# A change to a kernel

A Trainium2 kernel in raw Bass. Each change is traced through the code before it is run; then its result is given, and at the end why.

## The inputs

From the reference program:

~~~python
kernel_name = 'mk_conv_attn_hybrid_d4_conv_nhwc128_c0e06e'
~~~

The reference program's inputs, by name, type and shape:

~~~text
x: float32 [4, 64, 64, 128]
L0_conv_w_qkv: float32 [128, 384]
L0_conv_b_qkv: float32 [384]
L0_conv_w_dw: float32 [384, 1, 3, 3]
L0_conv_b_dw: float32 [384]
L0_conv_pconv_off_w: float32 [4, 32, 32, 3, 3]
L0_conv_w_off: float32 [4, 18, 128]
L0_conv_b_off: float32 [4, 18]
L0_conv_pconv_mask_w: float32 [32, 32, 3, 3]
L0_conv_w_mask: float32 [9, 128]
L0_conv_b_mask: float32 [9]
L0_conv_w_proj: float32 [128, 128]
L0_conv_b_proj: float32 [128]
L1_conv_w_qkv: float32 [128, 384]
L1_conv_w_out: float32 [128, 128]
L1_conv_b_out: float32 [128]
L1_conv_ln_scale: float32 [128]
L2_attn_Wq: float32 [128, 128]
L2_attn_bq: float32 [128]
L2_attn_Wk: float32 [128, 128]
L2_attn_bk: float32 [128]
L2_attn_Wv: float32 [128, 128]
L2_attn_bv: float32 [128]
L2_ffn_gate_w: float32 [64, 128]
L2_ffn_gate_b: float32 [64]
L2_ffn_weight1: float32 [64, 129, 512]
L2_ffn_weight2: float32 [64, 513, 128]
L3_attn_W: float32 [384, 128]
L3_attn_b: float32 [384]
L3_ffn_sigma: float32 [16]
L3_ffn_phi: float32 [4096, 16]
L3_ffn_M_u: float32 [4, 3, 128, 128]
L3_ffn_M_phi_plus: float32 [4, 16, 128, 128]
L3_ffn_M_phi_minus: float32 [4, 16, 128, 128]
L3_ffn_log_weights: float32 [4]
L3_ffn_gumbel: float32 [4]
~~~

## The kernel

This version passes the check below. Parts that the changes do not touch are left out, as marked.

~~~python
from contextlib import ExitStack
import numpy as np
import concourse.bass as bass
from concourse import mybir
F32 = mybir.dt.float32
F32R = mybir.dt.float32r
U32 = mybir.dt.uint32
I32 = mybir.dt.int32
ALU = mybir.AluOpType
ACT = mybir.ActivationFunctionType
AX = mybir.AxisListType.X
P = 128
BATCH, H, W, C = 4, 64, 64, 128
N = H * W
NT = N // P
GROUPS, HC, TAPS = 4, 32, 9
# ... lines 17 to 20 left out
PH = H + 2
# ... lines 22 to 24 left out
META = QUERY + C
SIZES = 4
FILTERS, LAGS = 16, 3
CH = 64
FREQ = 64
# ... lines 30 to 45 left out
    def sb(self, name, shape, dt=F32):
        return self.ctx.enter_context(self.nc.sbuf_tensor(f"{self.name}_{name}", shape, dt))
    def psum(self, name, shape):
        return self.ctx.enter_context(self.nc.psum_tensor(f"{self.name}_{name}", shape, F32))
    def sem(self, name):
        self.sems.append(self.nc.alloc_semaphore(f"{self.name}_{name}"))
        return self.sems[-1]
class Chain:
    def __init__(self, eng, sem, gate, base=0):
        self.eng, self.sem, self.gate, self.base, self.n = eng, sem, gate, base, 0
# ... lines 56 to 59 left out
def hold(eng, sem, value, gate):
    eng.wait_ge(sem, value)
    if not isinstance(value, int):
        eng.sem_inc(gate, 1)
# ... lines 64 to 69 left out
def token_norm(dve, step, gate, src, dst, stats, mv, ve, root, scratch, eps, s_var, s_std, round_):
# ... lines 71 to 77 left out
    dve.sem_inc(s_var, 1)
# ... lines 79 to 83 left out
def first_layers(nc, A, x, x_chan, records, meta, mid, mid_chan, out):
    AHEAD = 4
# ... lines 86 to 89 left out
    with ExitStack() as ctx:
        st = Stage(nc, ctx, "l01")
# ... lines 92 to 98 left out
        k_img, q_img = area[:, R1:R1 + N], area[:, R2:R2 + N]
        pads = [area[:, R3 + i * PH * PH:R3 + (i + 1) * PH * PH].rearrange("p (a b) -> p a b", b=PH) for i in range(3)]
# ... lines 101 to 128 left out
        row = [st.sb(f"row{i}", [P, META]) for i in range(AHEAD)]
# ... lines 130 to 181 left out
        s_first = st.sem("first")
# ... lines 183 to 191 left out
        a_var = st.sem("a_var")
        a_std = st.sem("a_std")
        a_bias = st.sem("a_bias")
        a_norm = st.sem("a_norm")
        a_dw = st.sem("a_dw")
        a_shift = st.sem("a_shift")
        a_form = st.sem("a_form")
        a_eff = st.sem("a_eff")
        a_blk = st.sem("a_blk")
        a_diag = st.sem("a_diag")
        a_qtop = st.sem("a_qtop")
        a_point = st.sem("a_point")
# ... lines 204 to 209 left out
        s_row = [st.sem(f"row{i}") for i in range(AHEAD)]
# ... lines 211 to 249 left out
        TOP, BOTTOM = (0, H // 2), (H // 2, H)
# ... lines 251 to 284 left out
        def after(jobs, kind, at=NG - 1):
# ... lines 286 to 303 left out
                pass
        block = ctx.enter_context(nc.Block())
        SHIFTS = ((0, 0, H), (1, 0, H), (2, 0, H))
        Y = H // 2 - 1
        SHIFTS_TOP = ((0, 0, Y), (1, 0, Y), (2, 0, Y))
        SHIFTS_ACT, SHIFTS_SP = ((0, Y, H), (2, Y, H - Y // 2)), ((1, Y, H), (2, H - Y // 2, H))
        def shift(eng, pieces):
            image = q_img[0:HC, :].rearrange("p (a b) -> p a b", b=W)
            for j, y0, y1 in pieces:
                lost = max(0, j - 1)
                eng.dma_start(pads[0][HC * j:HC * j + HC, 1 + y0:1 + y1, 1 - j + lost:1 - j + W], image[:, y0:y1, lost:W]).then_inc(a_shift, 16)
        def window(f, g, t):
            return pads[f][:, 8 * g + t // 3:8 * g + t // 3 + 8, t % 3:t % 3 + W]
        @block.sync
        def _(sp):
            def batch(dram, b):
                return dram[b:b + 1, :, :].rearrange("o (t p) c -> (o p) t c", p=P)
            def points(b):
                for slot in range(PG):
                    if slot == 0:
# ... lines 324 to 330 left out
                        sp.dma_start(wq_s[:, :], A["l0_w_qkv"]).then_inc(a_x, 16)
                        if b == 0:
                            sp.dma_start(wt_s, A["l0_pconv_off"]).then_inc(a_x, 16)
                            sp.dma_start(wt_m, A["l0_pconv_mask"]).then_inc(a_x, 16)
                    if b == 2 and slot in (1, 2, 3):
                        keep(1, slot)
                    if slot == 13:
# ... lines 338 to 342 left out
                        sp.wait_ge(a_dw, b * 3 + 1)
# ... lines 344 to 356 left out
            def keep(b, part, rows=(0, H)):
                half, dy = part // 2, part % 2
                kept = kv_t if b else kv_t0
                y0, y1 = rows
# ... lines 361 to 365 left out
            def linear(b):
                for slot in range(LG):
                    if slot == 0:
# ... lines 369 to 377 left out
                        sp.dma_start(w_s, A["l1_w_qkv"].rearrange("c (f d) -> c f d", d=C)).then_inc(l_chan_in, 16)
                        if b + 2 >= BATCH:
                            sp.wait_ge(l_fin, b)
                        sp.dma_start(wo_s, A["l1_w_out"]).then_inc(l_rest_in, 16)
                        sp.dma_start(ls_s, bcast(A["l1_ln_scale"], P)).then_inc(l_rest_in, 16)
                        sp.dma_start(bl_s, A["l1_b_out"].broadcast_to([P, C])).then_inc(l_rest_in, 16)
# ... lines 384 to 392 left out
            first = points(0)
# ... lines 394 to 396 left out
            sp.dma_start(wd_s[:, :, :], A["l0_w_dw"].rearrange("(f p) k -> p f k", p=P)).then_inc(s_first, 16)
            for dst, src in ((id_s, A["ident"]), (cx_s, A["cx"]), (base_s, A["base"]), (cy_s, A["cy"]), (ct_s, A["ctile"])):
                sp.dma_start(dst[:, :], src).then_inc(s_const, 16)
            sp.dma_start(bo_s[:, 0:2 * GT], bcast(A["l0_b_off"], P)).then_inc(s_const, 16)
            sp.dma_start(bo_s[:, 2 * GT:OFFS], bcast(A["l0_b_mask"], P)).then_inc(s_const, 16)
            sp.wait_ge(s_zero, 5)
            for g in range(GROUPS):
                sp.dma_start(wa_s[HC * g:HC * g + HC, 18 * g:18 * g + 18], A["l0_w_off"][0:HC, g, :]).then_inc(s_const, 16)
            sp.dma_start(wc_s[HC:P, 0:2 * GT].rearrange("p (g k) -> p g k", g=GROUPS), A["l0_w_off"][HC:P, :, :]).then_inc(s_const, 16)
            sp.dma_start(wc_s[HC:P, 2 * GT:OFFS], A["l0_w_mask"][HC:P, :]).then_inc(s_const, 16)
            sp.dma_start(wm_s[:, 2 * GT:OFFS], A["l0_w_mask"][0:HC, :]).then_inc(s_const, 16)
            sp.dma_start(wo0_s[:, :], A["l0_w_proj"]).then_inc(s_const, 16)
            sp.dma_start(bo0_s[:, :], A["l0_b_proj"].broadcast_to([P, C])).then_inc(s_const, 16)
# ... lines 410 to 420 left out
            side = sides(points, linear)
            for t in range(TILES + 3):
                if t < TILES:
# ... lines 424 to 433 left out
                    if t >= AHEAD:
                        sp.dma_start(row[s][:, :], meta[t // NT, t % NT, :, :]).then_inc(s_row[s], 16)
# ... lines 436 to 476 left out
        def _(pe):
            pe.wait_ge(s_first, FIRSTS)
            def points(b):
                done_act, done_offs, pj = acted(b), b * NG, plan(b)
                for slot in range(PG):
                    if slot == 8 and b == 0:
                        pe.wait_ge(s_const, CONSTS)
                        pe.wait_ge(s_zero, 5)
                        for dy in range(3):
                            o = effect[:, OFFS * dy:OFFS * dy + OFFS]
                            pe.matmul(o, wt_s[:, dy, :], wa_s[:, :], start=True, stop=False)
                            mm = pe.matmul(o, wt_m[:, dy, :], wm_s[:, :], start=False, stop=True)
                        mm.then_inc(a_form, 1)
# ... lines 490 to 493 left out
                    if slot == 5:
                        pe.wait_ge(a_nm, b + 1)
                        for i in range(3):
                            mm = pe.matmul(ps_s[:, 2 + i:3 + i], wq_s[:, i * P:i * P + P], sc[:, 3:4], start=True, stop=True)
                        mm.then_inc(a_bias, 1)
                    for n, (kind, at, own) in enumerate(pj):
# ... lines 500 to 514 left out
                        if kind == "vf":
                            if at == 0:
                                pe.wait_ge(a_diag, TAPS)
                            pe.wait_ge(a_act, 2 * NG if at == NG - 1 else NG + at + 2)
                            for t in range(TAPS):
                                last = pe.matmul(bank[:, :], taps[t], window(2, at, t), start=t == 0, stop=t == TAPS - 1)
                        if kind == "qt":
                            if at == 0 and b == 0:
                                pe.wait_ge(a_qtop, 1)
                            if at == int(b == 0):
                                pe.wait_ge(a_dw, b * 3 + 1)
                            for t in range(4):
                                i = 4 * at + t
                                last = pe.transpose(bank[:, t * P:t * P + P], q_img[:, i * P:i * P + P], id_s[:, :])
                        if kind == "offc":
                            if at == 0 and b == 0:
                                pe.wait_ge(a_shift, 48)
                                pe.wait_ge(a_eff, 1)
                            if at == int(b == 0):
                                pe.wait_ge(a_shift, b * 48 + 112)
                            o = bank[0:OFFS, :]
                            for dy in range(3):
                                pe.matmul(o, we_s[:, dy, :], pads[0][0:3 * HC, 8 * at + dy:8 * at + dy + 8, 0:W], start=dy == 0, stop=False)
                            last = pe.matmul(o, wc_s[:, :], q_img[:, at * 512:at * 512 + 512], start=False, stop=True)
                        if kind == "offs":
                            pe.wait_ge(a_act, done_act + taken(pj, after(pj, "offc", at)))
# ... lines 541 to 545 left out
            def linear(b):
                for slot in range(LG):
# ... lines 548 to 550 left out
                    if 22 <= slot < 30:
                        if slot == 22:
                            pe.wait_ge(l_act, b * LJ + FIRST["qt"])
                        for t in range(NT // 8 * (slot - 22), NT // 8 * (slot - 21)):
                            mm = pe.matmul(ps_c[:, 0:P], qv[:, t, 1, :], k_t[:, t, :], start=t == 0, stop=t == NT - 1)
                        if slot == 29:
                            mm.then_inc(l_ctx, 1)
# ... lines 558 to 603 left out
            side = sides(points, linear)
# ... lines 605 to 614 left out
        def _(act):
            def points(b):
                pj = plan(b)
                for slot in range(PG):
                    if slot == 4:
                        act.wait_ge(a_var, b + 1)
                        act.activation(sc[:, 2:3], sc[:, 4:5], ACT.Sqrt).then_inc(a_std, 1)
                    if slot == 8 and b == 0:
                        act.wait_ge(a_form, 1)
                        act.activation(we_s[:, :, :].rearrange("p d k -> p (d k)"), effect, ACT.Copy).then_inc(a_eff, 1)
                    if slot == 15 and b == 0:
# ... lines 626 to 635 stand in the diff
                        act.activation(off[:, t0:NT, 2 * GT:OFFS], off[:, t0:NT, 2 * GT:OFFS], ACT.Sigmoid).then_inc(a_sig, 1)
                    for n, (kind, at, own) in enumerate(pj):
                        if own + 2 * int(b >= 1) != slot or kind == "offs":
                            continue
# ... lines 640 to 711 left out
            def turned(t):
# ... lines 713 to 722 left out
            side = sides(points, linear)
# ... lines 724 to 739 left out
        def _(dve):
            dve.wait_ge(s_first, FIRSTS)
            step_a = Chain(dve, a_dve, s_gate[2])
# ... lines 743 to 752 left out
            def variance(chain, gsum, var, b):
# ... lines 754 to 758 left out
                dve.sem_inc(var, 1)
# ... lines 760 to 763 left out
            def filtered_whole(f, dst, rows=(0, H), t0=0, t1=TAPS):
                y0, y1 = rows
                to = dst.rearrange("p (a b) -> p a b", b=W)[:, y0:y1, :]
                for t in range(t0, t1):
                    win = pads[f][:, t // 3 + y0:t // 3 + y1, t % 3:t % 3 + W]
                    if t == 0:
                        step_a(dve.tensor_scalar(to, win, wd_s[:, f, 0:1], bd_s[:, f:f + 1], ALU.mult, ALU.add))
                    else:
                        step_a(dve.scalar_tensor_tensor(to, win, wd_s[:, f, t:t + 1], to, ALU.mult, ALU.add))
# ... lines 773 to 778 left out
            def points(b):
                pj = plan(b)
                img = (q_img, k_img, v_img if b else v_img0)
                def finished(f):
                    if f == 0:
                        step_a(margin(0, H))
                    dve.sem_inc(a_dw, 1)
# ... lines 786 to 788 left out
                def margin(y0, y1):
                    return dve.memset(pads[0][2 * HC:3 * HC, 1 + y0:1 + y1, W - 1], 0.0)
# ... lines 791 to 804 left out
                def located(part, t0, t1, work, rows, weights):
                    n, at = t1 - t0, slice(t0, t1)
                    py, px, level, above, y0, x0 = work
                    lower, upper = level, above
                    wgt = weights.rearrange("p t (k c) -> p t k c", c=CORNERS)
                    if part == 0:
# ... lines 811 to 813 left out
                        dve.sem_inc(a_point, 1)
# ... lines 815 to 832 left out
                for slot in range(PG):
# ... lines 834 to 837 left out
                    if slot == 4:
# ... lines 839 to 845 left out
                        step_a(ins)
# ... lines 847 to 849 left out
                    if slot == 7 and b == 0:
                        dve.wait_ge(a_act, NG)
                        filtered_whole(1, k_img)
                        blocks_of(1)
                        dve.wait_ge(a_act, 3 * NG + NG // 2)
# ... lines 855 to 863 stand in the diff
                        for part in range(5):
                            located(part, 0, AHEAD, early[0:6], early[6], early_w)
                        dve.wait_ge(a_act, taken(pj, after(pj, "qt", 0)))
                        for t in range(AHEAD):
# ... lines 868 to 876 stand in the diff
                                continue
                            if f == 0:
                                dve.wait_ge(a_act, acted(b) + min(NG, g + 2))
# ... lines 880 to 899 left out
                    if slot == 34:
                        dve.sem_inc(a_meta, 1)
                    yield
            def linear(b):
# ... lines 904 to 907 left out
                for slot in range(LG):
# ... lines 909 to 914 left out
                    if slot == 11:
# ... lines 916 to 918 left out
                        dve.sem_inc(l_kmax, 1)
# ... lines 920 to 922 left out
                    if slot == 20:
                        step_l(dve.tensor_tensor(q, q, hm.unsqueeze(3).broadcast_to(per), ALU.subtract))
                        dve.sem_inc(l_qmax, 1)
# ... lines 926 to 930 left out
                    if slot == 24:
                        step_l(dve.tensor_tensor(q, q, hs.unsqueeze(3).broadcast_to(per), ALU.mult))
                        dve.sem_inc(l_qdone, 1)
                    if slot == 31:
# ... lines 935 to 940 left out
                        dve.sem_inc(l_blk, 1)
# ... lines 942 to 952 left out
                    if slot == 45:
# ... lines 954 to 957 left out
                        dve.sem_inc(l_lvar, 1)
                        step_l(dve.tensor_copy(ls_p, ls_s))
                    if slot == 46:
# ... lines 961 to 967 left out
                        dve.sem_inc(l_fin, 1)
# ... lines 969 to 985 left out
            side = sides(points, linear)
# ... lines 987 to 1033 left out
def gate_layer(nc, x, wq_t, wk, wv, bq, bk, bv, gate_t, gate_b, ident, toks, picks, pooled):
    with ExitStack() as ctx:
        st = Stage(nc, ctx, "l2a")
# ... lines 1037 to 1067 left out
        s_x = [st.sem(f"x{b}") for b in range(BATCH)]
# ... lines 1069 to 1085 left out
        def first(b):
# ... lines 1087 to 1091 left out
        def turned(pair):
# ... lines 1093 to 1116 left out
        def _(pe):
            pe.wait_ge(s_const, 10 * 16)
            for n, (kind, b, g, _) in enumerate(jobs):
# ... lines 1120 to 1156 left out
                if kind == "pt" and g == NG - 1:
# ... lines 1158 to 1160 left out
                    for h in range(2):
                        for t in range(NT):
                            mm = pe.matmul(ps_t[:, 64 * h:64 * h + 64], unit[:, h, t, :], rest[:, t * P + 64 * h:t * P + 64 * h + 64],
# ... lines 1164 to 1289 left out
def expert_layer(nc, toks, pick, pooled, w1, b1, w2, b2, ident, out):
    with ExitStack() as ctx:
        st = Stage(nc, ctx, "l2b")
# ... lines 1293 to 1357 left out
        def _(pe):
            pe.wait_ge(s_const, 48)
            pe.wait_ge(s_pad, 3)
            def hidden(q):
# ... lines 1362 to 1367 left out
                for j in range(4):
                    mm = pe.matmul(ps_h[q % 2][32 * j:32 * j + 32, :], pool_s[:, 4 * q + j, :], w1_s[r][:, j, :],
                                   start=False, stop=True, tile_position=(0, 32 * j))
                mm.then_inc(s_h, 1)
            def turn(q):
# ... lines 1373 to 1375 left out
                for k in range(HCH):
                    mm = pe.transpose(ps_t[q % 2][:, k * P:k * P + P], act_h[q % 2][:, k, :], id_s[:, :])
                mm.then_inc(s_t, 1)
            def answer(q):
# ... lines 1380 to 1386 left out
                for k in range(HCH):
                    for j in range(4):
                        mm = pe.matmul(ps_o[q % 2][32 * j:32 * j + 32, :], act_t[q % 2][:, k, 32 * j:32 * j + 32], w2_s[r][:, j, k, :],
# ... lines 1390 to 1399 left out
            for pair in range(BATCH // 2):
                for g in range(JOBS):
# ... lines 1402 to 1404 left out
                    for t in range(2):
                        i = 2 * g + t
                        mm = pe.matmul(ps[n % 4][:, t * 2 * C:t * 2 * C + 2 * C], pick[:, pair, i * P:i * P + P],
# ... lines 1408 to 1421 left out
        def _(dve):
# ... lines 1423 to 1427 left out
            def copy(q):
                dve.wait_ge(s_t, q + 1)
                if q >= 2:
                    dve.wait_ge(s_o, q - 1)
                dve.tensor_copy(act_t[q % 2][:, :, :].rearrange("p k m -> p (k m)"), ps_t[q % 2][:, :]).then_inc(s_tc, 1)
# ... lines 1433 to 1448 left out
        st = Stage(nc, ctx, "l3c")
# ... lines 1450 to 1466 left out
        gate = st.gates()[0]
# ... lines 1468 to 1515 left out
def causal_attention_layer(nc, x, w_t, b_qk, b_v, causal, ident, tile_mask, mats_u, m_plus, m_minus, wgt, sg, mats, resid, normal, phi, dft_x, phi_hat, x_hat):
    V1 = C + 1
    with ExitStack() as ctx:
        st = Stage(nc, ctx, "l3a")
# ... lines 1520 to 1528 left out
        PIECE = 1024
        HALF = CH * C // 2
        dx = st.sb("dx", [P, P])
        xin = [st.sb(f"xin{i}", [P, PIECE]) for i in range(2)]
# ... lines 1533 to 1553 left out
        s_first = st.sem("first")
        s_piece = [st.sem(f"piece{i}") for i in range(2)]
        s_mixed = st.sem("mixed")
        s_x = [st.sem(f"x{i}") for i in range(2)]
# ... lines 1558 to 1607 left out
        def _(sp):
# ... lines 1609 to 1615 left out
            def pieces(b, two):
                image = normal[b, :, :].rearrange("(c s) d -> c (s d)", s=CH)
# ... lines 1618 to 1645 left out
        def _(pool):
            PARTS = [(sign, k) for sign in range(2) for k in range(0, FILTERS, KS)]
            pieces = [(i, sign, k) for i in range(1, SIZES) for sign, k in PARTS]
# ... lines 1649 to 1743 left out
        def _(act):
# ... lines 1745 to 1752 left out
            for n, (kind, b, g, who) in enumerate(jobs):
# ... lines 1754 to 1792 left out
                if kind == "phi" and g == 1:
                    act.wait_ge(s_act, taken(n, "act"))
                    act.dma_start(phi_hat, xout[0][:, :]).then_inc(s_hat[0], 16)
                if kind == "f" and c == 1:
                    act.wait_ge(s_act, taken(n, "act"))
                    at = HALF * h + PIECE * i
                    act.dma_start(x_hat[b, :, at:at + PIECE], xout[m % 3][:, :]).then_inc(s_hat[m % 3], 16)
# ... lines 1800 to 1802 left out
        def _(dve):
# ... lines 1804 to 1809 left out
            def one(b):
                dve.wait_ge(s_x[b % 2], 32 * (b // 2 + 1))
                token_norm(dve, step, s_gate[3], toks[b % 2], fresh, lst, lmv, lve[:, :], lrt[:, :], lsc[:, :], 1e-5, s_var, s_std, ROUND["one", b])
                dve.sem_inc(s_one, 1)
            def two(b):
                token_norm(dve, step, s_gate[3], toks[b % 2], unit, lst, lmv, lve[:, :], lrt[:, :], lsc[:, :], 1e-5, s_var, s_std, ROUND["two", b])
                dve.sem_inc(s_two, 1)
            def low(kind, b):
# ... lines 1818 to 1820 left out
                dve.sem_inc(s_low, 1)
            def joined(kind, b):
# ... lines 1823 to 1825 left out
                dve.sem_inc(s_elu, 1)
            def values(b):
                for g in range(NG):
# ... lines 1829 to 1832 left out
                    dve.sem_inc(s_v, 1)
            def masked(b):
                for g in range(NG):
# ... lines 1836 to 1839 left out
                    dve.sem_inc(s_v, 1)
            def states(b):
                for n, (kind, of, g, who) in enumerate(jobs):
                    if kind == "s" and of == b:
# ... lines 1844 to 1850 left out
                        dve.sem_inc(s_v, 1)
# ... lines 1852 to 1858 left out
            def lagged(b):
                tok = toks[b % 2]
                for g in range(NG):
# ... lines 1862 to 1866 left out
                    dve.sem_inc(s_v, 1)
                    step(dve.tensor_tensor(tok[:, four, :], tok[:, four, :], part[:, :, :], ALU.add))
                dve.sem_inc(s_res, 1)
# ... lines 1870 to 1872 left out
            for b in range(BATCH):
# ... lines 1874 to 1881 left out
                two(b)
                if b + 1 < BATCH:
                    low("q", b + 1)
# ... lines 1885 to 1891 stand in the diff
        mix = [st.sb(f"mix{i}", [P, CH, P, 2]) for i in range(2)]
        ms = st.sb("ms", [P, 4 * SETS, P])
        own = st.sb("xs", [P, 2, CH, 32])
        xs = [own, mats.rearrange("p a k e -> p (a k e)").rearrange("p (a m c) -> p a m c", a=2, c=32)]
# ... lines 1896 to 1902 stand in the diff
        yr = [st.sb(f"yr{i}", [P, 4, C]) for i in range(2)]
        yin = [st.sb(f"yin{i}", [P, BATCH, C]) for i in range(2)]
        yo = [st.sb(f"yo{i}", [P, BATCH, C]) for i in range(2)]
# ... lines 1906 to 1909 left out
        ps_m = st.psum("psm", [P, 512])
# ... lines 1911 to 1916 left out
        s_x = [st.sem(f"x{i}") for i in range(2)]
# ... lines 1918 to 1923 left out
        s_psic = st.sem("psic")
# ... lines 1925 to 1927 left out
        s_xt = st.sem("xt")
        s_xc = st.sem("xc")
# ... lines 1930 to 1932 left out
        s_invc = st.sem("invc")
# ... lines 1934 to 1938 left out
        class Turn:
            def __init__(self, i, s):
                self.i, self.s, self.n = i, s, 2 * i + s
            def has(self, k):
                return not isinstance(self.n, int) or 0 <= self.n + k < FREQ
            def pair(self, k):
                return self.i + (self.s + k) // 2
            def side(self, k):
                return (self.s + k) % 2
            def row(self, k):
                w = self.n + k
                return slice(w, w + 1) if isinstance(w, int) else bass.ds(w, 1)
# ... lines 1951 to 1959 left out
        def _(sp):
            gate = s_gate[0]
            sp.dma_start(id_s[:, :], ident).then_inc(s_const, 16)
            sp.dma_start(lag[:, :, :], lag_in).then_inc(s_const, 16)
            for ri in range(2):
                sp.dma_start(fil[CH * ri:CH * ri + CH, :, :], phi_hat[ri, :, :, :].rearrange("w s k -> s w k")).then_inc(s_const, 16)
            def load_phi(t, k):
                if t.has(k):
                    if t.has(k - 2):
                        hold(sp, s_psi, t.n + k - 1, gate)
                    sp.dma_start(tp[t.side(k)][:, :], dft_phi[t.row(k), :, :].rearrange("o p c -> (o p) c")).then_inc(s_tp[t.side(k)], 16)
            def load_x(t, k):
# ... lines 1972 to 1981 stand in the diff
                    hold(sp, s_yc, t.n + k + 1, gate)
                    at = y_raw[t.row(k), :, :, :]
                    sp.dma_start(at.rearrange("o c p e -> (o p) c e"), yr[s][:, :, :]).then_inc(s_raw[s], 16)
                    if t.has(k - 2):
                        hold(sp, s_inv, t.n + k - 1, gate)
                    sp.dma_start(to[s][:, :], dft_out[t.row(k), :, :].rearrange("o p c -> (o p) c")).then_inc(s_back[s], 16)
                    hold(sp, s_raw[s], 16 * t.pair(k) + 16, gate)
                    for ri in range(2):
                        sp.dma_start(yin[s][CH * ri:CH * ri + CH, :, :], at.rearrange("o c (g b r) e -> (o c g) b r e", b=BATCH, r=2)[:, :, ri, :]
# ... lines 1991 to 2005 left out
            for s in range(2):
                sp.wait_ge(s_out[s], 32 * (FREQ // 2))
        @block.gpsimd
        def _(pool):
# ... lines 2010 to 2012 left out
            pool.memset(xs[1], 0.0).then_inc(s_zero, 1)
            pool.wait_ge(s_const, CONSTS)
            pool.wait_ge(s_zero, 2)
            def body(t):
                if t.has(2):
# ... lines 2018 to 2020 left out
                    pool.tensor_copy(f, fil[:, t.row(2), :].broadcast_to([P, 8, FILTERS])).then_inc(s_four, 1)
# ... lines 2022 to 2025 left out
        def _(pe):
# ... lines 2027 to 2029 left out
            for i in range(4 * SETS):
# ... lines 2031 to 2033 left out
                for g in range(4):
                    e = 16 * (i // 4) + 4 * g + i % 4
                    mm = pe.matmul(bank[32 * g:32 * g + 32, i % 4 * P:i % 4 * P + P], joint[:, :, e], id_s[:, :], start=True, stop=True,
                                   tile_position=(0, 32 * g))
                if i % 4 == 3:
                    mm.then_inc(s_turn, 1)
# ... lines 2040 to 2042 left out
            def fill(t, q):
# ... lines 2044 to 2046 left out
                if q == 0 and t.has(-1):
                    hold(pe, s_seta, 2 * SETS * t.n, gate)
                    hold(pe, s_setd, 2 * SETS * t.n, gate)
                if q >= 1:
                    hold(pe, s_seta, 2 * SETS * t.n + 2 * q - 1, gate)
                    hold(pe, s_setd, 2 * SETS * t.n + 2 * q - 1, gate)
                for i in range(4):
                    for g in range(4):
                        bank = ps[(2 * q + g // 2) % 3][:, g % 2, :]
# ... lines 2056 to 2077 stand in the diff
                hold(pe, s_back[s], 48 * t.pair(-3) + 48, gate)
                if t.has(1):
                    hold(pe, s_psic, t.n + 2, gate)
# ... lines 2081 to 2103 stand in the diff
            def body(t):
# ... lines 2105 to 2118 stand in the diff
        def _(act):
            gate = s_gate[3]
            for j in range(0, 8, 2):
                act.wait_ge(s_turn, j + 1)
                act.activation(ms[:, 4 * j:4 * j + 4, :].rearrange("p i d -> p (i d)"), ps[j // 2 % 3][:, 0, :], ACT.Copy).then_inc(s_msa, 1)
            def keep(t, q):
                hold(act, s_fill, SETS * t.n + q + 1, gate)
# ... lines 2126 to 2129 left out
            def body(t):
# ... lines 2131 to 2139 left out
                if t.has(-3):
# ... lines 2141 to 2144 left out
                    act.activation(yo[s][:, :, :].rearrange("p b c -> p (b c)"), ps_m[:, :], ACT.Copy).then_inc(s_invc, 1)
# ... lines 2146 to 2150 left out
        def _(dve):
            gate = s_gate[4]
            dve.tensor_tensor(joint[:, 0:FILTERS, :], mats[:, 0, :, :], mats[:, 1, :, :], ALU.add).then_inc(s_mat, 1)
            dve.tensor_tensor(joint[:, FILTERS:2 * FILTERS, :], mats[:, 0, :, :], mats[:, 1, :, :], ALU.subtract).then_inc(s_mat, 1)
            for j in range(1, 8, 2):
                dve.wait_ge(s_turn, j + 1)
                dve.tensor_copy(ms[:, 4 * j:4 * j + 4, :].rearrange("p i d -> p (i d)"), ps[j // 2 % 3][:, 1, :]).then_inc(s_msd, 1)
            def keep(t, q):
                hold(dve, s_fill, SETS * t.n + q + 1, gate)
                for h in range(2):
# ... lines 2161 to 2180 stand in the diff
                    dve.tensor_copy(psi[t.side(1)][:, :], ps_m[:, 0:P]).then_inc(s_psic, 1)
# ... lines 2182 to 2189 stand in the diff
        st = Stage(nc, ctx, "l3r")
        PIECES = 4
        JOBS = BATCH // 2 * PIECES
        RING = 6
        COLS = CH * C // PIECES
# ... lines 2195 to 2197 left out
        dy = st.sb("dy", [P, CH])
# ... lines 2199 to 2211 left out
        def _(sp):
            sp.dma_start(dy[:, :], dft_y).then_inc(s_const, 16)
            for n in range(JOBS):
                pair, cols = at(n)
# ... lines 2216 to 2218 left out
                for h in range(2):
                    image = y_hat[2 * pair + h:2 * pair + h + 1, :, :, :, :].rearrange("b a w s d -> (b a w) (s d)")
                    sp.dma_start(yin[r][h][:, :], image[:, cols]).then_inc(s_in[r], 16)
                sp.dma_start(tok[r][:, :], chunks(resid, pair)[:, cols]).then_inc(s_in[r], 16)
        @block.tensor
        def _(pe):
            pe.wait_ge(s_const, 16)
            for n in range(JOBS):
                r = n % RING
                pe.wait_ge(s_in[r], 48 * (n // RING + 1))
                for g in range(NX):
# ... lines 2230 to 2232 left out
                    for h in range(2):
                        mm = pe.matmul(ps[m % 8][CH * h:CH * h + CH, :], dy[:, :], yin[r][h][:, g * 512:g * 512 + 512], start=True, stop=True)
                    mm.then_inc(s_job, 1)
# ... lines 2236 to 2242 left out
        def _(act):
            for n in range(JOBS):
                pair, cols = at(n)
                act.wait_ge(s_add, (n + 1) * NX)
                act.dma_start(chunks(out, pair)[:, cols], tok[n % RING][:, :]).then_inc(s_out[n % RING], 16)
            for r in range(RING):
                act.wait_ge(s_out[r], 16 * (1 + int(r + RING < JOBS)))
def host_constants():
    p = np.arange(P)
    ident = np.eye(P, dtype=np.float32)
# ... lines 2253 to 2255 left out
    by = ((k // 3 - 1)[None, :] * dil[:, None]).reshape(-1)
# ... lines 2257 to 2270 left out
    dft_x = np.concatenate([item0(cos, one), item0(-sin, alt)], 1)[:CH]
    dft_y = np.concatenate([item0(2 * cos, one), item0(-2 * sin, alt)], 1)[:CH].T / (2 * FREQ)
# ... lines 2273 to 2275 left out
    turn = 2 * np.pi * ((f[:, None, :] * s[None, :, None]) % (2 * N)) / (2 * N)
    co, si, none = np.cos(turn), np.sin(turn), np.zeros((FREQ, CH, CH))
    into = np.stack([np.stack([co, -si], -1), np.stack([si, co], -1)], 1)
    back = np.stack([np.stack([co, si], -1), np.stack([-si, co], -1)], 1) / CH
    first, last = slice(0, CH // 2), slice(CH // 2, CH)
    into[0, 1, :, first], into[0, 0, :, last] = 0, 0
    into[0, 1, :, last, 0], into[0, 1, :, last, 1] = co[0][:, last], -si[0][:, last]
    into[0, 0, :, 0, 1] = (-1.0) ** s
    back[0] *= 2
# ... lines 2285 to 2297 stand in the diff
    a = {n: np.asarray(i["L0_conv_" + n]) for n in ("w_qkv", "b_qkv", "w_dw", "b_dw", "pconv_off_w", "w_off", "b_off", "pconv_mask_w", "w_mask", "b_mask", "w_proj", "b_proj")}
    x_chan = np.asarray(i["x"]).reshape(BATCH, N, C).transpose(0, 2, 1)
    return dict(
        x_chan=x_chan, l0_w_qkv=a["w_qkv"], l0_b_qkv=a["b_qkv"].reshape(3, P).T, l0_w_dw=a["w_dw"].reshape(3 * C, TAPS), l0_b_dw=a["b_dw"].reshape(3, P).T,
        l0_pconv_off=a["pconv_off_w"].transpose(0, 1, 3, 4, 2).reshape(GROUPS * HC, 3, 3 * HC),
        l0_pconv_mask=a["pconv_mask_w"].transpose(0, 2, 3, 1).reshape(HC, 3, 3 * HC),
        l0_w_off=a["w_off"].transpose(2, 0, 1), l0_b_off=a["b_off"].reshape(-1),
        l0_w_mask=a["w_mask"].T, l0_b_mask=a["b_mask"], l0_w_proj=a["w_proj"], l0_b_proj=a["b_proj"].reshape(1, C))
def layers01(nc, x, mid, out, A):
# ... lines 2307 to 2311 left out
    return dict(l1_w_qkv=i["L1_conv_w_qkv"], l1_w_out=i["L1_conv_w_out"], l1_b_out=np.asarray(i["L1_conv_b_out"]).reshape(1, C),
                l1_ln_scale=i["L1_conv_ln_scale"])
# ... lines 2314 to 2323 left out
        st = Stage(nc, ctx, "l2")
# ... lines 2325 to 2338 left out
def layer3(nc, x, out, A):
    resid = nc.dram_tensor("l3_resid", (BATCH, N, C), F32).ap()
    normal = nc.dram_tensor("l3_normal", (BATCH, N, C), F32).ap()
    phi_hat = nc.dram_tensor("l3_phi_hat", (2, FREQ, CH, FILTERS), F32).ap()
    x_hat = nc.dram_tensor("l3_x_hat", (BATCH, 2, FREQ, CH, C), F32).ap()
    y_raw = nc.dram_tensor("l3_y_raw", (FREQ, 4, P, C), F32).ap()
    y_hat = nc.dram_tensor("l3_y_hat", (BATCH, 2, FREQ, CH, C), F32).ap()
    with ExitStack() as ctx:
        st = Stage(nc, ctx, "l3")
        mats = st.sb("mats", [P, 2, FILTERS, C])
# ... lines 2349 to 2352 left out
        chunk_mask = st.sb("chunk_mask", [P, 1])
        choose_candidate(nc, A["l3_log_weights"], A["l3_gumbel"], A["l3_sigma"], A["l3_m_u"],
                         A["tile_in"], A["chunk_in"], wgt, sg, mats_u, tile_mask, chunk_mask)
# ... lines 2356 to 2362 stand in the diff
    layers01(nc, A["x"], x1, x2, A)
    layer2(nc, x2, x3, A)
    layer3(nc, x3, out, A)
def kernel(**inputs):
    import concourse.bacc as bacc
    from concourse.bass_utils import run_bass_kernel_spmd
    arrays = dict(x=np.asarray(inputs["x"]).reshape(BATCH, N, C), **l0_arrays(inputs), **l1_arrays(inputs), **l2_arrays(inputs),
# ... lines 2370 to 2372 left out
    A = {n: nc.dram_tensor(n, a.shape, mybir.dt.from_np(a.dtype), kind="ExternalInput").ap() for n, a in arrays.items()}
# ... lines 2374 to 2377 left out
~~~

## The check

Each version is built for the chip and then run in the instruction-level simulator with its race detector on. The run must end, and the outputs must be finite and agree with the reference within bounds. A version can fail by a data race, a semaphore race, a deadlock, NaN or inf, wrong values, a read of memory that it has not written, or a refusal by the build. The simulator fills memory that was never written with NaN and refuses most reads of bytes that still belong to an earlier tile. The race detector takes semaphore waits and drains, with what follows from them, as order. Queue order serves between TensorE's matmuls and transposes, except in the row-tile case below; on another engine it does not order a compute instruction's write after an earlier compute instruction's read, whatever the distance. It also counts as data races, when nothing orders them, two engines on one PSUM bank and 32-partition quadrant, reads included; two matmuls from different row tiles of one tiling mode into one bank and quadrant; and two Pool instructions in which different Q7 cores both read or both write the same 16 partitions, the cores being counted from each operand's start partition. A wait on an engine's compute instruction covers its earlier compute instructions. Most reads of SBUF or PSUM bytes last written under another tensor's name are refused, padding included.

## Change 1, to the kernel above

~~~diff
--- before.py
+++ after.py
@@ -626,10 +626,10 @@
                         act.wait_ge(a_qtop, 1)
                         shift(act, SHIFTS_TOP)
                     if slot == 18 and b == 0:
+                        act.wait_ge(a_dw, 1)
+                        shift(act, SHIFTS_ACT)
                         act.wait_ge(a_point, 1)
                         act.activation(off[:, 0:AHEAD, 2 * GT:OFFS], off[:, 0:AHEAD, 2 * GT:OFFS], ACT.Sigmoid).then_inc(a_sig, 1)
-                        act.wait_ge(a_dw, 1)
-                        shift(act, SHIFTS_ACT)
                     if slot == 32:
                         t0 = 0 if b else AHEAD
                         act.wait_ge(a_point, signed(b, NT))
@@ -855,9 +855,12 @@
                         blocks_of(2, TOP)
                         filtered_whole(0, q_img, TOP)
                         margin(0, Y).then_inc(a_qtop, 1)
+                        filtered_whole(0, q_img, BOTTOM, 0, 3)
                         dve.wait_ge(a_act, 4 * NG)
                         blocks_of(2, BOTTOM)
-                        filtered_whole(0, q_img, BOTTOM, 0, 3)
+                        filtered_whole(0, q_img, BOTTOM, 3, TAPS)
+                        step_a(margin(Y, H))
+                        dve.sem_inc(a_dw, 3)
                         dve.wait_ge(s_const, CONSTS)
                         shifts(0)
                         dve.wait_ge(a_offs, 1)
@@ -868,9 +871,6 @@
                             dve.tensor_copy(row[t][:, GT:QUERY], early_w[:, t, :])
                             step_a(dve.tensor_copy(row[t][:, 0:GT].bitcast(U32), early[6].bitcast(U32)[:, t, :]))
                             dve.sem_inc(s_row[t], 16)
-                        filtered_whole(0, q_img, BOTTOM, 3, TAPS)
-                        step_a(margin(Y, H))
-                        dve.sem_inc(a_dw, 3)
                     for f, slots in ((0, (8, 9, 9, 10, 10, 11, 11, 12)), (1, range(14, 22)), (2, (26, 27, 28, 29, 30, 32, 34, 35))):
                         for g in range(NG):
                             if b == 0 or slots[g] != slot:
@@ -1885,7 +1885,7 @@
                 lagged(b)
                 if b + 1 < BATCH:
                     joined("q", b + 1)
-def spectral_products(nc, x_hat, phi_hat, mats, ident, dft_phi, dft_out, lag_in, y_raw, y_hat):
+def spectral_products(nc, x_hat, phi_hat, mats, ident, dft_phi, dft_in, dft_out, lag_in, y_raw, y_hat):
     with ExitStack() as ctx:
         st = Stage(nc, ctx, "l3p")
         SETS = 8
@@ -1896,7 +1896,7 @@
         fil = st.sb("fil", [P, FREQ, FILTERS])
         four = [st.sb(f"four{i}", [P, 8, FILTERS]) for i in range(2)]
         tp = [st.sb(f"tp{i}", [P, P]) for i in range(2)]
-        ti = [st.sb(f"ti{i}", [P, P]) for i in range(2)]
+        ti = [st.sb(f"ti{i}", [P, 2 * P]) for i in range(2)]
         to = [st.sb(f"to{i}", [P, P]) for i in range(2)]
         xin = [st.sb(f"xin{i}", [P, BATCH, C]) for i in range(2)]
         psi = [st.sb(f"psi{i}", [P, P]) for i in range(2)]
@@ -1972,10 +1972,10 @@
                 if t.has(k):
                     s = t.side(k)
                     if t.has(k - 2):
-                        hold(sp, s_xt, t.n + k - 1, gate)
+                        hold(sp, s_xt, 2 * (t.n + k - 1), gate)
                     for ri in range(2):
                         sp.dma_start(xin[s][CH * ri:CH * ri + CH, :, :], x_hat[:, ri, t.row(k), :, :].rearrange("b o s d -> (o s) b d")).then_inc(s_x[s], 16)
-                    sp.dma_start(ti[s][:, :], dft_phi[t.row(k), :, :].rearrange("o p c -> (o p) c")).then_inc(s_x[s], 16)
+                    sp.dma_start(ti[s][:, :], dft_in[t.row(k), :, :].rearrange("o p c -> (o p) c")).then_inc(s_x[s], 16)
             def turn_round(t, k):
                 if t.has(k):
                     s = t.side(k)
@@ -2056,22 +2056,22 @@
                         mm = pe.matmul(bank.rearrange("p (x c e) -> p x c e", x=2, e=2)[:, i // 2, :, i % 2], ms[32 * g:32 * g + 32, 4 * q + i, :],
                                        psi[s][32 * g:32 * g + 32, :], start=True, stop=True, tile_position=(32 * g, 0))
                 mm.then_inc(s_fill, 1)
-            def apply(t, parts):
+            def apply(t, c, parts=range(4)):
                 s = t.side(-1)
-                if parts[0] == 0:
+                if c == 0:
                     hold(pe, s_seta, 2 * SETS * t.n, gate)
                     hold(pe, s_setd, 2 * SETS * t.n, gate)
-                    hold(pe, s_xc, t.n, gate)
+                    hold(pe, s_xc, 2 * t.n, gate)
                     if t.has(-2):
                         hold(pe, s_yc, t.n - 1, gate)
-                for c, r in (divmod(n, 4) for n in parts):
+                for r in parts:
                     for kind in range(2):
                         flat = xs[s][:, kind, :, :].rearrange("p m c -> p (m c)")
                         for g in range(4):
                             m = 16 * c + 4 * g + r
                             mm = pe.matmul(ps_y[32 * g:32 * g + 32, c, :], flat[:, 32 * m - 8 * r:32 * m - 8 * r + 32], mix[s][:, :, 2 * m + kind, :],
                                            start=r == 0 and kind == 0, stop=r == 3 and kind == 1, tile_position=(0, 32 * g))
-                if parts[-1] == 15:
+                if c == 3 and r == 3:
                     mm.then_inc(s_y, 1)
             def invert(t):
                 s = t.side(-3)
@@ -2081,23 +2081,25 @@
                 if not t.has(0) and t.has(-4):
                     hold(pe, s_invc, t.n - 3, gate)
                 pe.matmul(ps_m[:, :], to[s][:, :], yin[s][:, :, :].rearrange("p b c -> p (b c)"), start=True, stop=True).then_inc(s_inv, 1)
-            def image(t):
+            def image(t, half):
                 s = t.side(0)
-                hold(pe, s_x[s], 48 * t.pair(0) + 48, gate)
-                if t.has(-3):
-                    hold(pe, s_invc, t.n - 2, gate)
+                if half == 0:
+                    hold(pe, s_x[s], 48 * t.pair(0) + 48, gate)
+                    if t.has(-3):
+                        hold(pe, s_invc, t.n - 2, gate)
+                    else:
+                        hold(pe, s_psic, t.n + 2, gate)
                 else:
-                    hold(pe, s_psic, t.n + 2, gate)
-                for b in range(BATCH):
-                    mm = pe.matmul(ps_m[:, P * b:P * b + P], xin[s][:, b, :], ti[s][:, :], start=True, stop=True)
+                    hold(pe, s_xc, 2 * t.n + 1, gate)
+                for b in range(2):
+                    mm = pe.matmul(ps_m[:, 256 * b:256 * b + 256], xin[s][:, 2 * half + b, :], ti[s][:, :], start=True, stop=True)
                 mm.then_inc(s_xt, 1)
-            PIECES = {0: range(0, 3), 2: range(3, 7), 4: range(7, 10), 5: range(10, 12), 6: range(12, 14), 7: range(14, 16)}
             def spectrum(t):
                 s = t.side(2)
                 hold(pe, s_tp[s], 16 * t.pair(2) + 16, gate)
                 hold(pe, s_four, 2 * t.n + 6, gate)
                 if t.has(0):
-                    hold(pe, s_xc, t.n + 1, gate)
+                    hold(pe, s_xc, 2 * t.n + 2, gate)
                 elif t.has(1):
                     hold(pe, s_psic, t.n + 2, gate)
                 pe.matmul(ps_m[:, 0:P], four[s][:, :, :].rearrange("p g k -> p (g k)"), tp[s][:, :], start=True, stop=True).then_inc(s_psi, 1)
@@ -2105,14 +2107,18 @@
                 for q in range(SETS):
                     if t.has(0):
                         fill(t, q)
+                    if q in (0, 2, 4) and t.has(-1):
+                        apply(t, q // 2)
                     if q == 1 and t.has(-3):
                         invert(t)
-                    if q == 3 and t.has(0):
-                        image(t)
+                    if q in (3, 5) and t.has(0):
+                        image(t, q // 2 - 1)
+                    if q == 6 and t.has(-1):
+                        apply(t, 3, (0, 1))
                     if q == 7 and t.has(2):
                         spectrum(t)
-                    if q in PIECES and t.has(-1):
-                        apply(t, PIECES[q])
+                    if q == 7 and t.has(-1):
+                        apply(t, 3, (2, 3))
             for n in range(-2, FREQ + 3):
                 body(Turn(n // 2, n % 2))
         @block.scalar
@@ -2161,20 +2167,10 @@
                     x = 8 * q + 4 * h + 2
                     dve.tensor_copy(mix[t.side(0)][:, x:x + 2, :, :].rearrange("p x c e -> p (x c e)"),
                                     ps[(2 * q + h) % 3][:, 1, :]).then_inc(s_setd, 1)
-            def image(t):
-                hold(dve, s_xt, t.n + 1, gate)
-                first = isinstance(t.n, int) and t.n == 0
-                straight, turned = (xs[t.side(0)][:, a, :, 0:2 * BATCH].rearrange("p m (b r) -> p b m r", r=2) for a in range(2))
-                got = ps_m[:, :].rearrange("p (b m r) -> p b m r", b=BATCH, r=2)
-                m0 = int(first)
-                if first:
-                    dve.tensor_copy(straight[:, :, :, 0], got[:, :, :, 0])
-                    dve.tensor_copy(straight[:, :, 1:CH, 1], got[:, :, 1:CH, 1])
-                    dve.tensor_copy(turned[:, :, 0:1, 1], got[:, :, 0:1, 1])
-                else:
-                    dve.tensor_copy(straight, got)
-                dve.tensor_copy(turned[:, :, m0:CH, 1], got[:, :, m0:CH, 0])
-                dve.tensor_scalar(turned[:, :, m0:CH, 0], got[:, :, m0:CH, 1], -1.0, None, ALU.mult).then_inc(s_xc, 1)
+            def image(t, half):
+                hold(dve, s_xt, 2 * t.n + half + 1, gate)
+                dve.tensor_copy(xs[t.side(0)][:, :, :, 4 * half:4 * half + 4].rearrange("p a m (b r) -> p b a m r", b=2),
+                                ps_m[:, :].rearrange("p (b a m r) -> p b a m r", b=2, a=2, r=2)).then_inc(s_xc, 1)
             def body(t):
                 if t.has(1):
                     hold(dve, s_psi, t.n + 2, gate)
@@ -2182,8 +2178,8 @@
                 if t.has(0):
                     for q in range(SETS):
                         keep(t, q)
-                        if q == 3:
-                            image(t)
+                        if q in (3, 5):
+                            image(t, q // 2 - 1)
             turns(dve, body)
 def spectral_return(nc, y_hat, dft_y, chunk_mask, resid, out):
     with ExitStack() as ctx:
@@ -2285,13 +2281,17 @@
     back[0, :, :, first, 1], back[0, :, :, last, 0] = 0, 0
     back[0, 0, :, last, 1], back[0, 1, :, last, 1] = 2 * co[0][:, last] / CH, -2 * si[0][:, last] / CH
     back[0, 0, :, 0, 0], back[0, 1, :, 0, 0] = 1 / CH, (-1.0) ** s / CH
+    turned = np.stack([-into[..., 1], into[..., 0]], -1)
+    straight = into.copy()
+    straight[0, :, :, 0, 1], turned[0, :, :, 0, 0], turned[0, :, :, 0, 1] = 0, 0, into[0, :, :, 0, 1]
     dft_phi = into.reshape(FREQ, P, P)
+    dft_in = np.stack([straight, turned], 3).reshape(FREQ, P, 2 * P)
     dft_out = back.transpose(0, 1, 3, 4, 2).reshape(FREQ, P, P)
     lag_in = np.broadcast_to((p[:, None] % 2 == np.arange(8)[None, :] % 2)[:, :, None], (P, 8, FILTERS))
     causal = p[:, None] <= p[None, :]
     tile_in = np.broadcast_to(np.arange(NT)[None, :] < (NT >> np.arange(SIZES))[:, None], (P, SIZES, NT))
     chunk_in = p[:, None] % CH < (CH >> np.arange(SIZES))[None, :]
-    l3 = dict(dft_phi=dft_phi, dft_out=dft_out, lag_in=lag_in, dft_x=dft_x, dft_y=dft_y, causal=causal, tile_in=tile_in, chunk_in=chunk_in)
+    l3 = dict(dft_phi=dft_phi, dft_in=dft_in, dft_out=dft_out, lag_in=lag_in, dft_x=dft_x, dft_y=dft_y, causal=causal, tile_in=tile_in, chunk_in=chunk_in)
     l3 = {n: a.astype(np.float32) for n, a in l3.items()}
     return dict(**l3, ident=ident, gmean=gmean, cy=cy, cx=cx, ctile=ctile, base=base)
 def l0_arrays(i):
@@ -2356,7 +2356,7 @@
         causal_attention_layer(nc, x, A["l3_w_t"], A["l3_b_qk"], A["l3_b_v"], A["causal"], A["ident"], tile_mask,
                                mats_u, A["l3_m_plus"], A["l3_m_minus"], wgt, sg, mats, resid, normal, A["l3_phi"], A["dft_x"], phi_hat.rearrange("a w s k -> (a w) (s k)"),
                                x_hat.rearrange("b a w s d -> b (a w) (s d)"))
-        spectral_products(nc, x_hat, phi_hat, mats, A["ident"], A["dft_phi"], A["dft_out"], A["lag_in"], y_raw, y_hat)
+        spectral_products(nc, x_hat, phi_hat, mats, A["ident"], A["dft_phi"], A["dft_in"], A["dft_out"], A["lag_in"], y_raw, y_hat)
         spectral_return(nc, y_hat, A["dft_y"], chunk_mask, resid, out)
 def build(nc, A, out):
     x1, x2, x3 = (nc.dram_tensor(f"x{i}", (BATCH, N, C), F32).ap() for i in (1, 2, 3))
~~~

### Trace

1. The diff in order.
 - ACT slot 18, b = 0: `act.wait_ge(a_dw, 1)` and `shift(act, SHIFTS_ACT)` move ahead of the `a_point` wait and Sigmoid. Touches a_dw, a_shift, pads[0], q_img.
 - DVE slot 7, b = 0: the BOTTOM filter taps 0..2 move before the `4 * NG` wait. Taps 3..8, `margin(Y, H)` and `dve.sem_inc(a_dw, 3)` move from the end of the block to before `shifts(0)` and `dve.wait_ge(a_offs, 1)`.
 - spectral_products: new DRAM operand dft_in, and ti grows from 128 to 256 columns.
 - load_x: s_xt threshold doubled, ti loaded from dft_in.
 - PE apply: split by c, with s_xc thresholds doubled. PE image: two halves of two 256-column matmuls into ps_m. Spectrum threshold: 2n+2.
 - PE body: new places for apply and image.
 - DVE image: one copy per half into xs.
 - Host: dft_in built and passed.

2. Bottom filtering. `filtered_whole(0, q_img, BOTTOM, 0, 3)` reads pads[0] rows 32 and up (t//3 = 0). The top shifts, issued after a_qtop, write rows 1 to 31, since Y = 31. Taps 3..8 read rows 33..65. The row ranges are disjoint, so a top shift in flight does not meet either filter part. The final `step_a(margin(Y, H))` writes column 63 of rows 32..64 on partitions 64..95. The j = 2 shift starts at source column 1 and writes columns 0..62, so the margin and the shift do not overlap. The data ranges here close.

3. Can the earlier a_dw make a cycle? It now needs a_act 32 and no longer a_offs 1. ACT slot 18 waits for a_dw, then a_point. In the old code a_point already followed both the a_act 32 wait and `dve.wait_ge(a_offs, 1)`, so ACT had to get that far before slot 18 anyway. One wait was dropped and none added in front of a_dw, so likely no cycle forms.

4. What did the removed order protect? a_shift is one semaphore for all shifts: `.then_inc(a_shift, 16)`. SHIFTS_TOP has three pieces, giving 48. SHIFTS_ACT has two, giving 32, and SHIFTS_SP two, giving 32. The total is 112, which matches `b * 48 + 112` at b = 0. PE offc at 0 runs `pe.wait_ge(a_shift, 48)`, meaning "the three top shifts have landed". That holds only if no bottom shift can increment before the wait is passed.

5. The old chain: PE passes a_shift 48, does offc 0, ACT evacuates it, PE does offs 0, DVE passes `dve.wait_ge(a_offs, 1)`, later DVE raises a_dw, and SP and ACT start the bottom shifts. Every bottom increment therefore followed the 48 wait.

6. The new chain on ACT. a_point for part 0 followed a_offs 1, and offs 0 waits `a_act` up to offc 0's evacuation. The old slot 18 waited for a_point, so ACT must have evacuated offc 0 before slot 18, or the passing code would deadlock. ACT's bottom shifts thus still follow PE's 48 wait, through ACT's own wait for that matmul. The ACT half closes.

7. The new chain on SP. SP at slot 13 runs `sp.wait_ge(a_dw, b * 3 + 1)`, which is 1 at b = 0, and its shift pieces follow in lines left out; 112 requires them. a_dw is now raised after DVE has seen a_act 32, before any a_offs wait. Does a_act 32 imply offc 0 passed? The thresholds read as k jobs to 8 (`filtered_whole(1, ...)` after NG), v to 16 (vf waits NG + at + 2), q to 24, vf to 32 (28 opens the TOP blocks, 32 the BOTTOM ones). If offc 0 stood among the first 32, 4*NG would not mean that the last vf group was evacuated. Moreover offc 0 needs the top shifts, which need a_qtop, raised after a_act 28. So a_act 32 can be reached with offc 0 still waiting.

8. Schedule by hand. DVE raises a_qtop; ACT issues three top DMAs. DVE runs the bottom taps, sees a_act 32 and raises a_dw by 3. SP issues two bottom DMAs. If one top DMA has landed (16) and both SP ones land (32), a_shift reads 48 with two top shifts outstanding. Intermediate counts mix likewise. The Trainium skill's DMA page says that two DMAs in flight sharing one semaphore can satisfy a wait with the other's engine completions, and that completion is not FIFO per issuing engine. The DVE filtering in between is long, but elapsed time is not order. Nothing printed makes SP follow a_shift 48. Lines 338 to 342 and 344 to 356 are left out, so a wait there cannot be excluded, but the old code needed none. A wait that different increments can meet follows.

9. spectral counters. xin[s] is reused by item n+k after item n+k-2; items 0..n+k-2 raise s_xt 2(n+k-1) times, which matches. For item n-1, apply needs s_xc = 2n, which matches: n = 1 gives 2. Image half 1 waits 2n+1, so half 0 of ps_m has been copied. Spectrum waits 2n+2, so half 1 has been copied. At n = 63 the last s_xc is 128, and apply at n = 64 waits 128.

10. Buffers. xs[s] for item n was last read by apply of item n-2, in body n-1, finishing with parts (2, 3) at q = 7. DVE's copy waits for s_xt raised by a later PE matmul; PE matmuls complete in program order. mix[s] is likewise free before body n's first fill. ps_y groups c = 0..3 run one after another; splitting c = 3 puts only other banks' matmuls between, so `start` at c + 1 clears bits of finished groups only. This closes.

11. The new operand. xs strides are a 2048, m 32, b 2, r 1. Since 64 * 32 = 2048, a and m join; on the ps_m side a is 128 and m is 2, joining too. One source in PSUM, destination in SBUF, fp32: legal for VectorE. Each matmul writes 256 fp32 columns, and two fill the 2 KiB bank.

12. Values. Old turned was [-got1, got0]; host `turned` is [-into1, into0]. At frequency 0, m = 0, the old code left straight r = 1 and turned r = 0 at zero and put got1 into turned r = 1; the host lines set exactly those. The stack on axis 3 gives columns (a, m, r), as the copy reads them. ti grows 1 KiB in total. This closes.

13. Weighing. The spectral part appears consistent. The fault is in the first layer: a_dw no longer follows a_offs, so SP's bottom-shift increments and the top ones can both meet `pe.wait_ge(a_shift, 48)`. A data race on pads[0] rows 1..31 would be its consequence, so the semaphore race should be reported first. The remaining doubt is the unprinted SP lines.

Verdict before the run: it fails with a semaphore race (chance of passing: 17 in 100).

### Result

The version failed with a semaphore race.

~~~text
SemaphoreRace: SP (I-117) increments semaphore 117:l01_a_shift from 48 to 64 and is not ordered after PE (I-3306)'s wait for it >= 48, which can be met by Activation (I-5505) (incremented it to 16), Activation (I-5506) (incremented it to 32), Activation (I-5507) (incremented it to 48) and also by Activation (I-5506) (incremented it to 32), Activation (I-5507) (incremented it to 48) and this update: on hardware the wait may pass after either.
~~~

## Trying a fix

Steps 4, 7 and 8 found this fault: the SP bottom shift's 48 to 64 update can replace the first top shift among the counts that PE's `a_shift` wait takes. DVE must see all three top increments before raising `a_dw`, which gates both bottom halves.

~~~diff
--- before.py
+++ after.py
@@ -861,4 +861,5 @@
                         filtered_whole(0, q_img, BOTTOM, 3, TAPS)
                         step_a(margin(Y, H))
+                        dve.wait_ge(a_shift, 48)
                         dve.sem_inc(a_dw, 3)
                         dve.wait_ge(s_const, CONSTS)
~~~

Until `a_dw` rises only the three top shifts can raise `a_shift`, so 48 on DVE means all of them. Every bottom increment then follows those that PE's wait counts, without waiting for `a_offs`. The top shifts need `a_qtop`, raised earlier on DVE, so a deadlock is unlikely. The main risk is a left-out SP or PE line that relied on the old late `a_dw`, or a hidden spectral fault; the counts there match. Chance of passing: 80 in 100.

The patched version passed the check.

The run confirms that the race is gone and that DVE's extra wait causes no deadlock; the patched version was not run on a chip. The patch cures the fault, as bottom shifts follow all three landed top ones. It gives up raising `a_dw` while those land. A separate semaphore for the top shifts, or a wait by SP before its own pieces at b = 0, would spare DVE that wait.

## Why change 1 failed

For a wait for at least a count, an uncounted increment is safe when it is ordered after the wait, or after the increments that the wait counted; the checker applies this rule. Before the change the `a_job` wait in `shifts(0)`, ahead of `a_dw`, supplied the first order: it follows `offs` 0, which follows the evacuated `offc` 0.

A chip would be exposed too: `offc` 0 could read rows of pads[0] whose shift has not landed (not run).

The trace in hindsight. The forecast of the trace was right, and by the true cause; steps 4, 5, 7 and 8 decided it. Step 8's mix (one top, two SP) differs from the message's (two ACT, one SP); both sum to 48.

Step 13 is false in "A data race on pads[0] rows 1..31": `offc` 0 reads rows 0..9, so the overlap with the top shifts is rows 1..9. Step 3 is false in "One wait was dropped": `dve.sem_inc(a_dw, 3)` moved ahead of three printed waits, `dve.wait_ge(s_const, CONSTS)`, `dve.wait_ge(a_offs, 1)` and `dve.wait_ge(a_act, taken(pj, after(pj, "qt", 0)))`. Its conclusion that no cycle forms still stands: the patched version, with one wait more, passed. Step 4 is false in "That holds only if no bottom shift can increment before the wait is passed": a bottom increment is also safe when it is ordered after the three top increments, and the patch relies on that order.

Step 7 rested on an inferred job order and on left-out SP lines; the message settles that no wait there orders SP after PE. The patched version carries the spectral part unchanged and passes, which supports steps 9 to 12.

To carry over. When a producer's signal is moved ahead of a wait, check each semaphore that the released DMAs share with earlier ones: a partial-count wait on it may have relied on the removed order. If so, give the earlier DMAs their own semaphore, or order the released DMAs after that wait, or after the increments that it counts, as the patch does by waiting for the full count before the signal.
